# Expert-sorted dispatch of the mixture-of-experts stage: per-slot token index lists in DRAM in place of a sorted copy of the activations

A Trainium2 kernel in Tile, reviewed for correctness before it was run.

## The reference

~~~python
import numpy as np
import jax
import jax.numpy as jnp
def _softmax(x, axis=-1):
    return jax.nn.softmax(x, axis=axis)
def _gelu(x):
    return jax.nn.gelu(x, approximate=True)
def _silu(x):
    return jax.nn.silu(x)
def _sigmoid(x):
    return jax.nn.sigmoid(x)
def _layernorm(x, axis=-1, eps=1e-05):
    m = jnp.mean(x, axis=axis, keepdims=True)
    v = jnp.var(x, axis=axis, keepdims=True)
    return (x - m) / jnp.sqrt(v + eps)
def _scatter_add(tgt, idx, src, axis=0):
    return tgt.at[idx].add(src)
def _segment_sum(src, seg, n):
    return jax.ops.segment_sum(src, seg, n)
kernel_name = 'mk_flamingo_gated_d1_seqx_r4_7cdfb2'
def setup_inputs(seed: int=0):
    np.random.seed(seed)
    _w = jnp.asarray
    def _rec_inputs():
        import jax
        import jax.numpy as jnp
        _rk = jax.random.key(seed)
        x = -0.0002928 + 1 * jax.random.normal(jax.random.fold_in(_rk, 1), (8, 512, 256), jnp.float32)
        _lenS = 512 - jax.random.randint(jax.random.fold_in(_rk, 7), (8,), 0, max(1, 512 // 4) + 1, jnp.int32)
        _lenS2 = 512 - jax.random.randint(jax.random.fold_in(_rk, 8), (8,), 0, max(1, 512 // 4) + 1, jnp.int32)
        _ctx_512P = jax.random.normal(jax.random.fold_in(_rk, 11), (8, 16, 128), jnp.float32)
        _ctx_512c = jax.random.dirichlet(jax.random.fold_in(_rk, 511), 0.3 * jnp.ones((16,), jnp.float32), (8, 512))
        _ctx_512t = jnp.einsum('bsk,bkd->bsd', _ctx_512c, _ctx_512P)
        _ctx_512t = _ctx_512t * jax.lax.rsqrt(jnp.mean(jnp.square(_ctx_512t)) + 1e-12) * 0.953939
        ctx_512 = -1.52775e-05 + 0.999936 * (_ctx_512t + 0.3 * jax.random.normal(jax.random.fold_in(_rk, 611), (8, 512, 128), jnp.float32))
        _g = jax.random.normal(jax.random.fold_in(_rk, 9001), (2, 1), jnp.float32)
        _g = jnp.sign(_g) * jnp.maximum(jnp.abs(_g), 1.0) + (_g == 0) * 1.0
        g_xattn = _g[0]
        g_ffn = _g[1]
        return (x, ctx_512, g_xattn, g_ffn)
    x, ctx_512, g_xattn, g_ffn = _rec_inputs()
    def _L0_xattn_setup():
        import jax, jax.numpy as jnp
        import numpy as np
        NUM_HEADS = 16
        HEAD_DIM = 64
        Q_DIM = 256
        KV_DIM = 128
        INNER = NUM_HEADS * HEAD_DIM
        key = jax.random.key(seed)
        ks = jax.random.split(key, 7)
        B, N, M = (32, 128, 512)
        q = jax.random.normal(ks[0], (B, N, Q_DIM), dtype=jnp.float32)
        kv = jax.random.normal(ks[1], (B, M, KV_DIM), dtype=jnp.float32)
        Wq = jax.random.normal(ks[2], (Q_DIM, INNER), dtype=jnp.float32) / np.sqrt(Q_DIM)
        Wk = jax.random.normal(ks[3], (KV_DIM, INNER), dtype=jnp.float32) / np.sqrt(KV_DIM)
        Wv = jax.random.normal(ks[4], (KV_DIM, INNER), dtype=jnp.float32) / np.sqrt(KV_DIM)
        Wo = jax.random.normal(ks[5], (INNER, Q_DIM), dtype=jnp.float32) / np.sqrt(INNER)
        bo = jax.random.normal(ks[6], (Q_DIM,), dtype=jnp.float32) * 0.01
        return {'q': q, 'kv': kv, 'Wq': Wq, 'Wk': Wk, 'Wv': Wv, 'Wo': Wo, 'bo': bo}
    _L0_xattn_all = _L0_xattn_setup()
    _L0_xattn_in = {k: v for k, v in _L0_xattn_all.items() if k in ('Wq', 'Wk', 'Wv', 'Wo', 'bo')}
    del _L0_xattn_all
    def _L0_ffn_setup():
        import jax, jax.numpy as jnp
        import numpy as np
        TOP_K = 2
        N_EXPERTS = 8
        key = jax.random.key(seed)
        k1, k2, k3, k4 = jax.random.split(key, 4)
        B, C, L, O, E = (8, 1024, 256, 256, N_EXPERTS)
        scale = 1.0 / np.sqrt(L)
        return {'x': jax.random.normal(k1, (B, C, L), dtype=jnp.float32), 'gate_w': jax.random.normal(k2, (E, L), dtype=jnp.float32) * scale, 'expert_w': jax.random.normal(k3, (E, O, L), dtype=jnp.float32) * scale, 'expert_b': jax.random.normal(k4, (E, O), dtype=jnp.float32) * scale}
    _L0_ffn_all = _L0_ffn_setup()
    _L0_ffn_in = {k: v for k, v in _L0_ffn_all.items() if k in ('gate_w', 'expert_w', 'expert_b')}
    del _L0_ffn_all
    return {'x': x, 'ctx_512': ctx_512, 'g_xattn': g_xattn, 'g_ffn': g_ffn, 'L0_xattn_Wq': _L0_xattn_in['Wq'], 'L0_xattn_Wk': _L0_xattn_in['Wk'], 'L0_xattn_Wv': _L0_xattn_in['Wv'], 'L0_xattn_Wo': _L0_xattn_in['Wo'], 'L0_xattn_bo': _L0_xattn_in['bo'], 'L0_ffn_gate_w': _L0_ffn_in['gate_w'], 'L0_ffn_expert_w': _L0_ffn_in['expert_w'], 'L0_ffn_expert_b': _L0_ffn_in['expert_b']}
def reference(x, ctx_512, g_xattn, g_ffn, L0_xattn_Wq, L0_xattn_Wk, L0_xattn_Wv, L0_xattn_Wo, L0_xattn_bo, L0_ffn_gate_w, L0_ffn_expert_w, L0_ffn_expert_b):
    import jax
    import jax.numpy as jnp
    def _L0_xattn_ref(q, kv, Wq, Wk, Wv, Wo, bo):
        import jax, jax.numpy as jnp
        import numpy as np
        NUM_HEADS = 16
        HEAD_DIM = 64
        Q_DIM = 256
        KV_DIM = 128
        INNER = NUM_HEADS * HEAD_DIM
        B, N, _ = q.shape
        M = kv.shape[1]
        scale = HEAD_DIM ** (-0.5)
        qh = (q @ Wq).reshape(B, N, NUM_HEADS, HEAD_DIM).transpose(0, 2, 1, 3)
        kh = (kv @ Wk).reshape(B, M, NUM_HEADS, HEAD_DIM).transpose(0, 2, 1, 3)
        vh = (kv @ Wv).reshape(B, M, NUM_HEADS, HEAD_DIM).transpose(0, 2, 1, 3)
        scores = jnp.einsum('bhnd,bhmd->bhnm', qh, kh) * scale
        attn = jax.nn.softmax(scores, axis=-1)
        out = jnp.einsum('bhnm,bhmd->bhnd', attn, vh)
        out = out.transpose(0, 2, 1, 3).reshape(B, N, INNER)
        return out @ Wo + bo
    def _L0_ffn_ref(x, gate_w, expert_w, expert_b):
        import jax, jax.numpy as jnp
        import numpy as np
        TOP_K = 2
        N_EXPERTS = 8
        B, C, L = x.shape
        E, O, _ = expert_w.shape
        xt = x.reshape(-1, L)
        router_logits = jnp.einsum('tl,el->te', xt, gate_w)
        probs = jax.nn.softmax(router_logits.astype(jnp.float32), axis=-1)
        routing_weights, selected = jax.lax.top_k(probs, TOP_K)
        comb = jnp.sum(jax.nn.one_hot(selected, E, dtype=routing_weights.dtype) * routing_weights[..., None], axis=1)
        comb = comb.astype(x.dtype)
        out = jnp.zeros((xt.shape[0], O), dtype=x.dtype)
        for e in range(E):
            ye = xt @ expert_w[e].T + expert_b[e]
            out = out + ye * comb[:, e:e + 1]
        return out.reshape(B, C, O)
    x = x + jnp.tanh(g_xattn[0]) * _L0_xattn_ref(_layernorm(x, axis=-1), ctx_512, L0_xattn_Wq, L0_xattn_Wk, L0_xattn_Wv, L0_xattn_Wo, L0_xattn_bo)
    x = x + jnp.tanh(g_ffn[0]) * _L0_ffn_ref(_layernorm(x, axis=-1), L0_ffn_gate_w, L0_ffn_expert_w, L0_ffn_expert_b)
    return x
_drawn_inputs = setup_inputs
def setup_inputs(seed=0):
    import zlib
    import numpy as np
    out = dict(_drawn_inputs(seed))
    spreads = {}
    factors = {}
    for name, (base, spread) in spreads.items():
        noise = np.random.default_rng([zlib.crc32(name.encode()), seed]).standard_normal(out[name].shape)
        drawn = base * np.exp(spread * noise) if base else spread * noise
        out[name] = jnp.asarray(drawn.astype(out[name].dtype))
    for name, factor in factors.items():
        out[name] = (out[name] * factor).astype(out[name].dtype)
    return out
~~~

## The kernel before

This version passed the check below.

~~~python
from contextlib import ExitStack
import concourse.bass as bass
import concourse.tile as tile
from concourse import mybir
from concourse.bass import ts
from concourse.masks import make_identity, make_upper_triangular
from concourse._compat import with_exitstack
F32 = mybir.dt.float32
AF = mybir.ActivationFunctionType
ALU = mybir.AluOpType
AX = mybir.AxisListType
P = 128
LN_EPS = 1e-5
I32 = mybir.dt.int32
@with_exitstack
def kernel_body(
    ctx: ExitStack,
    tc: tile.TileContext,
    x: bass.AP,
    ctxT: bass.AP,
    g_xattn: bass.AP,
    g_ffn: bass.AP,
    wq: bass.AP,
    wk: bass.AP,
    wv: bass.AP,
    wo: bass.AP,
    bo: bass.AP,
    gate_wT: bass.AP,
    expert_wT: bass.AP,
    expert_b: bass.AP,
    out: bass.AP,
):
    nc = tc.nc
    B, N, D = x.shape
    _, C, M = ctxT.shape
    INNER = wq.shape[1]
    E, O = expert_b.shape
    HD = 64
    NP_ = INNER // P
    NT = N // P
    MT = M // P
    KD = D // P
    SCALE = HD ** -0.5
    assert C == P and O == D and M == 512 and N == 512
    const = ctx.enter_context(tc.tile_pool(name="const", bufs=1))
    xpool = ctx.enter_context(tc.tile_pool(name="xpool", bufs=3))
    work = ctx.enter_context(tc.tile_pool(name="work", bufs=2))
    single = ctx.enter_context(tc.tile_pool(name="single", bufs=1))
    qkp = ctx.enter_context(tc.tile_pool(name="qkp", bufs=2))
    vp = ctx.enter_context(tc.tile_pool(name="vp", bufs=2))
    aop = ctx.enter_context(tc.tile_pool(name="aop", bufs=NP_ - 2))
    ppool = ctx.enter_context(tc.tile_pool(name="ppool", bufs=4))
    ptp = ctx.enter_context(tc.tile_pool(name="ptp", bufs=2))
    xTp = ctx.enter_context(tc.tile_pool(name="xTp", bufs=1))
    moe = ctx.enter_context(tc.tile_pool(name="moe", bufs=2))
    wep = ctx.enter_context(tc.tile_pool(name="wep", bufs=2))
    comb = ctx.enter_context(tc.tile_pool(name="comb", bufs=2))
    plan_p = ctx.enter_context(tc.tile_pool(name="plan", bufs=1))
    dram = ctx.enter_context(tc.tile_pool(name="dram", bufs=1, space=bass.MemoryType.DRAM))
    route = ctx.enter_context(tc.tile_pool(name="route", bufs=1))
    small = ctx.enter_context(tc.tile_pool(name="small", bufs=4))
    ps_s = ctx.enter_context(tc.tile_pool(name="ps_s", bufs=2, space=bass.MemoryType.PSUM))
    ps_m = ctx.enter_context(tc.tile_pool(name="ps_m", bufs=4, space=bass.MemoryType.PSUM))
    xs, cts = {}, {}
    def load_batch(b):
        cts[b] = work.tile([P, M], F32, tag="ctxT", name=f"ctxT_{b}")
        nc.sync.dma_start(out=cts[b], in_=ctxT[b])
        xs[b] = xpool.tile([P, NT, D], F32, tag="x", name=f"x_{b}")
        nc.sync.dma_start(out=xs[b], in_=x[b].rearrange("(t p) d -> p t d", p=P))
    cts[0] = work.tile([P, M], F32, tag="ctxT", name="ctxT_0")
    xs[0] = xpool.tile([P, NT, D], F32, tag="x", name="x_0")
    wk_sb = const.tile([P, INNER], F32, name="wk_sb")
    wv_sb = const.tile([P, INNER], F32, name="wv_sb")
    wq_sb = const.tile([P, KD, INNER], F32, name="wq_sb")
    x_in, wq_in = x[0].rearrange("(t p) d -> p t d", p=P), wq.rearrange("(k p) i -> p k i", p=P)
    nc.sync.dma_start(out=xs[0][:, : NT // 2], in_=x_in[:, : NT // 2])
    nc.scalar.dma_start(out=xs[0][:, NT // 2 :], in_=x_in[:, NT // 2 :])
    nc.sync.dma_start(out=cts[0], in_=ctxT[0])
    nc.scalar.dma_start(out=wk_sb, in_=wk)
    nc.sync.dma_start(out=wq_sb[:, 0], in_=wq_in[:, 0])
    nc.scalar.dma_start(out=wq_sb[:, 1], in_=wq_in[:, 1])
    nc.sync.dma_start(out=wv_sb, in_=wv)
    gts = const.tile([P, 2], F32, name="gts")
    nc.scalar.dma_start(out=gts[:, 0:1], in_=g_xattn.partition_broadcast(P))
    nc.scalar.dma_start(out=gts[:, 1:2], in_=g_ffn.partition_broadcast(P))
    bo_bc = comb.tile([P, D], F32, tag="acc", name="bo_bc")
    nc.scalar.dma_start(out=bo_bc, in_=bo.partition_broadcast(P))
    wo_sb = const.tile([P, NP_, D], F32, name="wo_sb")
    gw_sb = const.tile([P, KD, E], F32, name="gw_sb")
    eb2 = const.tile([P, 2 * O], F32, name="eb2")
    tg = const.tile([P, 2], F32, name="tg")
    tgbo = const.tile([P, D], F32, name="tgbo")
    rev = const.tile([P, NT, E], F32, name="rev")
    cgs = [const.tile([P, NT, 32], F32, name=f"cg_{i}") for i in range(2)]
    GROUPS = [(0, 4), (4, B - 1)]
    CAP = 4 * N
    FAR = 1.0e6
    tri = const.tile([P, P], F32, name="tri")
    ones = const.tile([P, P], F32, name="ones")
    NL = 2 * 4 * NT + E
    lin = const.tile([P, NL], F32, name="lin")
    idx = const.tile([P, NL], F32, name="idx")
    thr = const.tile([P, CAP // P], F32, name="thr")
    eoff = const.tile([P, E], F32, name="eoff")
    itmp = const.tile([P, NL], I32, name="itmp")
    group_of = {b: g for g, (b0, b1) in enumerate(GROUPS) for b in range(b0, b1)}
    NTILES = [2 * (b1 - b0) * NT + E for b0, b1 in GROUPS]
    cnt, mks, addrs, wts = {}, {}, {}, {}
    xsort, ysort, x1d = {}, {}, {}
    for g, (b0, b1) in enumerate(GROUPS):
        nt_g = (b1 - b0) * NT
        cnt[g] = const.tile([P, E], F32, name=f"cnt_{g}")
        for k in range(2):
            mks[g, k] = const.tile([P, nt_g, E], F32, name=f"mk_{g}_{k}")
            addrs[g, k] = const.tile([P, nt_g], F32, name=f"addr_{g}_{k}")
            wts[g, k] = const.tile([P, nt_g], F32, name=f"wt_{g}_{k}")
        xsort[g] = dram.tile([E * CAP, D], F32, name=f"xsort_{g}")
        ysort[g] = dram.tile([NTILES[g] * P, O], F32, name=f"ysort_{g}")
        for b in range(b0, b1):
            x1d[b] = dram.tile([P, NT, D], F32, name=f"x1d_{b}")
    xgs = [const.tile([P, 2, D], F32, name=f"xg_{i}") for i in range(2)]
    ident = const.tile([P, P], F32, name="ident")
    mhalf = const.tile([P, NT], F32, name="mhalf")
    nc.gpsimd.memset(mhalf, -0.5)
    make_identity(nc, ident)
    def late_setup():
        nc.sync.dma_start(out=wo_sb, in_=wo.rearrange("(c p) d -> p c d", p=P))
        nc.sync.dma_start(out=gw_sb, in_=gate_wT.rearrange("(k p) e -> p k e", p=P))
        nc.gpsimd.memset(eb2, 0.0)
        for t in range(NT):
            nc.sync.dma_start(out=eb2[32 * t : 32 * t + E, ts(t % 2, O)], in_=expert_b)
        nc.scalar.activation(tg, gts, AF.Tanh)
        nc.gpsimd.tensor_scalar(tgbo, bo_bc, tg[:, 0:1], 1.0, ALU.mult, ALU.mult)
        for e in range(E):
            nc.gpsimd.memset(rev[:, :, e : e + 1], float(E - e))
        for cg in cgs:
            nc.gpsimd.memset(cg, 0.0)
    def sort_setup():
        make_upper_triangular(nc, tri, diag=False)
        nc.gpsimd.memset(ones, 1.0)
        nc.gpsimd.iota(itmp, pattern=[[P, NL]], base=0, channel_multiplier=1)
        nc.gpsimd.tensor_copy(lin, itmp)
        nc.gpsimd.iota(itmp, pattern=[[1, NL]], base=0, channel_multiplier=0)
        nc.gpsimd.tensor_copy(idx, itmp)
        nc.gpsimd.tensor_scalar(thr, idx[:, : CAP // P], float(P), 0.0, ALU.mult, ALU.add)
        nc.gpsimd.tensor_scalar(eoff, idx[:, :E], float(CAP), 0.0, ALU.mult, ALU.add)
        for g in range(len(GROUPS)):
            nc.gpsimd.memset(cnt[g], 0.0)
        for xg in xgs:
            nc.gpsimd.memset(xg, 0.0)
    def gate_wo(c):
        w = wo_sb[:, 2 * c : 2 * c + 2, :]
        nc.gpsimd.tensor_scalar(w, w, tg[:, 0:1], 1.0, ALU.mult, ALU.mult)
    def load_batch(b):
        cts[b] = work.tile([P, M], F32, tag="ctxT", name=f"ctxT_{b}")
        nc.sync.dma_start(out=cts[b], in_=ctxT[b])
        xs[b] = xpool.tile([P, NT, D], F32, tag="x", name=f"x_{b}")
        nc.sync.dma_start(out=xs[b], in_=x[b].rearrange("(t p) d -> p t d", p=P))
    lns, xTs = {}, {}
    def ln_stats(b, which, t):
        if t == 0:
            st = small.tile([P, NT, nc.vector.BN_STATS_DIM], F32, tag="st", name=f"st_{which}_{b}")
            mv = small.tile([P, NT, nc.vector.BN_AGGR_DIM], F32, tag="mv", name=f"mv_{which}_{b}")
            lns[which, b] = [st, mv]
        st, mv = lns[which, b]
        nc.vector.bn_stats(st[:, t, :], xs[b][:, t, :])
        nc.vector.bn_aggr(mv[:, t, :], st[:, t, :])
    def ln_rstd(b, which):
        mv = lns[which, b][1]
        ve = small.tile([P, NT], F32, tag="ve", name=f"ve_{which}_{b}")
        nc.vector.tensor_scalar_add(ve, mv[:, :, 1], LN_EPS)
        rstd = small.tile([P, NT], F32, tag="rstd", name=f"rstd_{which}_{b}")
        nc.gpsimd.tensor_tensor(rstd, ve, mhalf, ALU.pow)
        xn = single.tile([P, NT, D], F32, tag=f"xn_{which}", name=f"xn_{which}_{b}")
        lns[which, b] += [rstd, xn]
    def ln_apply(b, which, t):
        _, mv, rstd, xn = lns[which, b]
        nc.vector.tensor_scalar(
            xn[:, t, :], xs[b][:, t, :], mv[:, t, 0:1], rstd[:, t : t + 1],
            ALU.subtract, ALU.mult,
        )
    def ln_T(b, which):
        xn = lns[which, b][3]
        xT = xTp.tile([P, KD, N], F32, tag=which, name=f"xT_{which}_{b}")
        xTs[which, b] = xT
        for k in range(KD):
            tp = ps_m.tile([P, NT, P], F32, tag="m", name=f"lnT_{which}_{b}_{k}")
            for t in range(NT):
                nc.tensor.transpose(tp[:, t, :], xn[:, t, ts(k, P)], ident)
            nc.scalar.copy(xT[:, k, :], tp.rearrange("p t n -> p (t n)"))
    def add_bias(b):
        nc.gpsimd.tensor_tensor(
            xs[b], xs[b], tgbo.unsqueeze(1).to_broadcast([P, NT, D]), ALU.add
        )
    qs, ks, vs, probs, tts, pts, aos = {}, {}, {}, {}, {}, {}, {}
    def proj_v(b, g, h):
        if h == 0:
            vs[b, g] = vp.tile([P, MT, 2 * P], F32, tag="v", name=f"v_{b}_{g}")
        pv = ps_m.tile([P, 2, 2 * P], F32, tag="m", name=f"pv_{b}_{g}_{h}")
        for r in range(2):
            nc.tensor.matmul(
                pv[:, r, :], lhsT=cts[b][:, ts(2 * h + r, P)], rhs=wv_sb[:, ts(g, 2 * P)],
                start=True, stop=True,
            )
        nc.scalar.copy(vs[b, g][:, 2 * h : 2 * h + 2, :], pv)
    def proj_q(b, hp):
        q = qkp.tile([P, N], F32, tag="q", name=f"q_{b}_{hp}")
        pq = ps_m.tile([P, N], F32, tag="m", name=f"pq_{b}_{hp}")
        for k in range(KD):
            nc.tensor.matmul(
                pq, lhsT=wq_sb[:, k, ts(hp, P)], rhs=xTs["q", b][:, k, :],
                start=(k == 0), stop=(k == KD - 1),
            )
        nc.scalar.mul(q, pq, SCALE)
        qs[b, hp] = q
    def proj_k(b, hp):
        kt = qkp.tile([P, M], F32, tag="k", name=f"k_{b}_{hp}")
        pk = ps_m.tile([P, M], F32, tag="m", name=f"pk_{b}_{hp}")
        nc.tensor.matmul(pk, lhsT=wk_sb[:, ts(hp, P)], rhs=cts[b], start=True, stop=True)
        nc.scalar.copy(
            kt.rearrange("p (q r i) -> p q r i", q=4, r=MT),
            pk.rearrange("p (r q i) -> p q r i", q=4, r=MT),
        )
        ks[b, hp] = kt
    def scores(b, hp, nt):
        q, kt = qs[b, hp], ks[b, hp]
        sc = ps_s.tile([P, 2, M], F32, tag="s", name=f"sc_{b}_{hp}_{nt}")
        for j in range(2):
            nc.tensor.matmul(
                sc[:, j, :], lhsT=q[ts(j, HD), ts(nt, P)], rhs=kt[ts(j, HD), :],
                start=True, stop=True,
            )
        return sc
    def softmax(b, hp, nt, sc):
        u = f"{b}_{hp}_{nt}"
        nm = small.tile([P, 2], F32, tag="nm", name=f"nm_{u}")
        nc.vector.tensor_reduce(nm, sc, AX.X, ALU.max, negate=True)
        p = ppool.tile([P, 4, 2, P], F32, tag="p", name=f"p_{u}")
        ss = small.tile([P, 2], F32, tag="ss", name=f"ss_{u}")
        for j in range(2):
            nc.scalar.activation(
                p[:, :, j, :], sc[:, j, :].rearrange("p (q c) -> p q c", q=4), AF.Exp,
                bias=nm[:, j : j + 1], accum_out=ss[:, j : j + 1],
            )
        probs[b, hp, nt] = (p, ss)
    def normalise(b, hp, nt):
        p, ss = probs[b, hp, nt]
        rs = small.tile([P, 2], F32, tag="rs", name=f"rs_{b}_{hp}_{nt}")
        nc.vector.reciprocal(rs, ss)
        for j in range(2):
            nc.gpsimd.tensor_scalar(
                p[:, :, j, :], p[:, :, j, :], rs[:, j : j + 1], 1.0, ALU.mult, ALU.mult
            )
    def transposes(b, hp, nt):
        p, _ = probs.pop((b, hp, nt))
        if nt == 0:
            tts[b, hp] = ptp.tile([P, 4 * 2 * MT, NT, 32], F32, tag="tt", name=f"tt_{b}_{hp}")
        nc.vector.transpose(
            tts[b, hp][:, :, nt, :],
            p.rearrange("p q j c -> p (q j c)").rearrange("p (k l) -> p k l", l=32),
        )
    def exchange(b, hp):
        tt = tts.pop((b, hp)).rearrange("p (q k) t l -> p q (k t l)", q=4)
        pt = ptp.tile([P, 4, 2, MT, NT * 32], F32, tag="pt", name=f"pt_{b}_{hp}")
        pts[b, hp] = pt
        for q in range(4):
            for a in range(4):
                nc.sync.dma_start(
                    out=pt[ts(q, 32), a].rearrange("i j r n -> i (j r n)"),
                    in_=tt[ts(a, 32), q],
                )
    def values(b, hp):
        pt = pts.pop((b, hp))
        v = vs[b, hp // 2]
        ao = aop.tile([P, N], F32, tag="ao", name=f"ao_{b}_{hp}")
        aos[b, hp] = ao
        av = ps_m.tile([P, N], F32, tag="m", name=f"av_{b}_{hp}")
        for mt in range(MT):
            for j in range(2):
                c = (hp % 2) * P + j * HD
                nc.tensor.matmul(
                    av[ts(j, HD), :],
                    lhsT=v[:, mt, c : c + HD],
                    rhs=pt[:, :, j, mt, :],
                    start=(mt == 0), stop=(mt == MT - 1),
                )
        nc.scalar.copy(
            ao.rearrange("p (t a l) -> p a t l", a=4, l=32),
            av.rearrange("p (a t l) -> p a t l", a=4, l=32),
        )
    HC = NP_ // 2
    def out_proj(b, half, t):
        po = ps_m.tile([P, 512], F32, tag="m", name=f"po_{b}_{half}_{t}")[:, :D]
        for i in range(HC):
            c = half * HC + i
            nc.tensor.matmul(
                po, lhsT=aos[b, c][:, ts(t, P)], rhs=wo_sb[:, c, :],
                start=(i == 0), stop=(i == HC - 1),
            )
        nc.vector.tensor_tensor(xs[b][:, t, :], po, xs[b][:, t, :], ALU.add)
    rt = {}
    def bc(ap):
        return ap.unsqueeze(2).to_broadcast([P, NT, E])
    def te(tag, b, w=E, dt=F32, n=1):
        sh = [P] + ([n] if n > 1 else []) + [NT] + ([w] if w > 1 else [])
        return route.tile(sh, dt, tag=tag, name=f"{tag}_{b}")
    def logits(b):
        xT = xTs["f", b]
        pl = ps_m.tile([P, 512], F32, tag="m", name=f"pl_{b}")[:, : NT * E]
        for t in range(NT):
            for k in range(KD):
                nc.tensor.matmul(
                    pl[:, ts(t, E)], lhsT=xT[:, k, ts(t, P)], rhs=gw_sb[:, k, :],
                    start=(k == 0), stop=(k == KD - 1),
                )
        lg = te("lg", b)
        nc.vector.tensor_copy(lg.rearrange("p t e -> p (t e)"), pl)
        rt[b] = lg
    def route1(b):
        lg = rt[b]
        m1 = te("m1", b, 1)
        nc.vector.tensor_reduce(m1, lg, AX.X, ALU.max)
        d1 = te("d1", b)
        nc.vector.tensor_tensor(d1, lg, bc(m1), ALU.subtract)
        ex = te("ex", b)
        nc.scalar.activation(ex, d1, AF.Exp)
        key = te("key", b)
        nc.vector.scalar_tensor_tensor(key, d1, 0.0, rev, ALU.is_equal, ALU.mult)
        km = te("km", b, 1)
        nc.vector.tensor_reduce(km, key, AX.X, ALU.max)
        mk1 = te("mk1", b)
        nc.vector.tensor_tensor(mk1, key, bc(km), ALU.is_equal)
        rt[b] = (d1, ex, mk1)
    def route2(b):
        d1, ex, mk1 = rt[b]
        d2 = te("d2", b)
        nc.vector.scalar_tensor_tensor(d2, mk1, -3.0e38, d1, ALU.mult, ALU.add)
        m2 = te("m2", b, 1)
        nc.vector.tensor_reduce(m2, d2, AX.X, ALU.max)
        eq2 = te("eq2", b)
        nc.vector.tensor_tensor(eq2, d2, bc(m2), ALU.is_equal)
        key2 = te("key2", b)
        nc.vector.tensor_tensor(key2, eq2, rev, ALU.mult)
        km2 = te("km2", b, 1)
        nc.vector.tensor_reduce(km2, key2, AX.X, ALU.max)
        mk2 = te("mk2", b)
        nc.vector.tensor_tensor(mk2, key2, bc(km2), ALU.is_equal)
        mk = te("mk", b)
        nc.vector.tensor_tensor(mk, mk1, mk2, ALU.add)
        rt[b] = (ex, mk, mk1, mk2)
    def route3(b):
        ex, mk, mk1, mk2 = rt[b]
        se = te("se", b, 1)
        nc.vector.tensor_reduce(se, ex, AX.X, ALU.add)
        rse = te("rse", b, 1)
        nc.vector.reciprocal(rse, se)
        pr = te("pr", b)
        nc.vector.tensor_tensor(pr, ex, bc(rse), ALU.mult)
        cg = cgs[b % 2]
        nc.vector.scalar_tensor_tensor(
            cg[:, :, :E], pr, tg[:, 1:2], mk, ALU.mult, ALU.mult
        )
        rt[b] = (cg, mk, mk1, mk2)
    def mine(t_, b):
        t0 = (b - GROUPS[group_of[b]][0]) * NT
        return t_[:, t0 : t0 + NT]
    def ranks(b):
        mk = rt[b][1].rearrange("p t e -> p (t e)")
        pr = ps_m.tile([P, 512], F32, tag="m", name=f"pr_{b}")[:, : 2 * NT * E]
        nc.tensor.matmul(pr[:, : NT * E], lhsT=tri, rhs=mk, start=True, stop=True)
        nc.tensor.matmul(pr[:, NT * E :], lhsT=ones, rhs=mk, start=True, stop=True)
        rt[b] += (pr.rearrange("p (s t e) -> p s t e", s=2, t=NT),)
    def places(b):
        cg, _, mk1, mk2, pr = rt[b]
        g = group_of[b]
        pos = te("pos", b)
        for t in range(NT):
            nc.vector.tensor_tensor(pos[:, t], pr[:, 0, t], cnt[g], ALU.add)
            nc.vector.tensor_tensor(cnt[g], pr[:, 1, t], cnt[g], ALU.add)
        nc.vector.tensor_tensor(
            pos, pos, eoff.unsqueeze(1).to_broadcast([P, NT, E]), ALU.add
        )
        ai = te("ai", b, 1, I32, 2)
        for k, mk in enumerate((mk1, mk2)):
            nc.vector.tensor_copy(mine(mks[g, k], b), mk)
            pm = te("pm", b)
            nc.vector.tensor_tensor(pm, mk, pos, ALU.mult)
            nc.vector.tensor_reduce(mine(addrs[g, k], b), pm, AX.X, ALU.add)
            nc.vector.tensor_copy(ai[:, k], mine(addrs[g, k], b))
            wm = te("pm", b)
            nc.vector.tensor_tensor(wm, mk, cg[:, :, :E], ALU.mult)
            nc.vector.tensor_reduce(mine(wts[g, k], b), wm, AX.X, ALU.add)
        rt[b] = (cg, ai)
    scattered = {}
    def scatter(b, t):
        g = group_of[b]
        ai, xn = rt[b][1], lns["f", b][3]
        for k in range(2):
            i = nc.gpsimd.indirect_dma_start(
                out=xsort[g][:, :],
                out_offset=bass.IndirectOffsetOnAxis(ap=ai[:, k, t : t + 1], axis=0),
                in_=xn[:, t, :],
                in_offset=None,
            )
            scattered.setdefault(g, []).append(i)
    plans = {}
    def pt_(tag, g, w, dt=F32):
        return plan_p.tile([P] + w, dt, tag=tag, name=f"{tag}_{g}")
    def plan1(g):
        nt_e = pt_("nte", g, [E])
        cmp_ = pt_("cmp", g, [E, CAP // P])
        sh = [P, E, CAP // P]
        nc.vector.tensor_tensor(
            cmp_, cnt[g].unsqueeze(2).to_broadcast(sh), thr.unsqueeze(1).to_broadcast(sh),
            ALU.is_gt,
        )
        nc.vector.tensor_reduce(nt_e, cmp_, AX.X, ALU.add)
        first = pt_("first", g, [E])
        nc.vector.memset(first[:, 0:1], 0.0)
        for e in range(E - 1):
            nc.vector.tensor_tensor(
                first[:, e + 1 : e + 2], first[:, e : e + 1], nt_e[:, e : e + 1], ALU.add
            )
        shift, limit = pt_("shift", g, [E]), pt_("limit", g, [E])
        nc.vector.scalar_tensor_tensor(shift, first, -float(P), eoff, ALU.mult, ALU.add)
        nc.vector.tensor_tensor(limit, eoff, cnt[g], ALU.add)
        plans[g] = (first, shift, limit)
    def plan2(g):
        T = NTILES[g]
        first, shift, limit = plans[g]
        ge = pt_("ge", g, [NL, E + 1])[:, :T]
        nc.vector.memset(ge[:, :, E:], 0.0)
        nc.vector.tensor_tensor(
            ge[:, :, :E], idx[:, :T].unsqueeze(2).to_broadcast([P, T, E]),
            first.unsqueeze(1).to_broadcast([P, T, E]), ALU.is_ge,
        )
        ef, ei = pt_("ef", g, [NL])[:, :T], pt_("ei", g, [NL], I32)[:, :T]
        nc.vector.tensor_reduce(ef, ge, AX.X, ALU.add)
        nc.vector.tensor_scalar_add(ei, ef, -1.0)
        oh = pt_("oh", g, [NL, E])[:, :T]
        nc.vector.tensor_tensor(oh, ge[:, :, :E], ge[:, :, 1:], ALU.subtract)
        plans[g] = (shift, limit, ei, oh)
    def plan3(g):
        T = NTILES[g]
        shift, limit, ei, oh = plans[g]
        sh = [P, T, E]
        row, lim = pt_("row", g, [NL])[:, :T], pt_("lim", g, [NL])[:, :T]
        for dst, v in ((row, shift), (lim, limit)):
            om = pt_("om", g, [NL, E])[:, :T]
            nc.vector.tensor_tensor(om, oh, v.unsqueeze(1).to_broadcast(sh), ALU.mult)
            nc.vector.tensor_reduce(dst, om, AX.X, ALU.add)
        nc.vector.tensor_tensor(row, row, lin[:, :T], ALU.add)
        nc.vector.tensor_tensor(lim, row, lim, ALU.is_ge)
        rows = pt_("rows", g, [NL], I32)[:, :T]
        nc.vector.scalar_tensor_tensor(rows, lim, FAR, row, ALU.mult, ALU.add)
        plans[g] = (shift, ei, rows)
    def plan4(g):
        shift, ei, rows = plans[g]
        n = (GROUPS[g][1] - GROUPS[g][0]) * NT
        back = []
        for k in range(2):
            om = pt_("om", g, [NL, E])[:, :n]
            nc.vector.tensor_tensor(
                om, mks[g, k], shift.unsqueeze(1).to_broadcast([P, n, E]), ALU.mult
            )
            sm = pt_("sm", g, [NL])[:, :n]
            nc.vector.tensor_reduce(sm, om, AX.X, ALU.add)
            bk = pt_(f"back{k}", g, [NL], I32)[:, :n]
            nc.vector.tensor_tensor(bk, addrs[g, k], sm, ALU.subtract)
            back.append(bk)
        plans[g] = (ei, rows, back)
    NXG = len(xgs)
    wpair, xgT, ystored = {}, {}, {}
    def fetch(g, i):
        ei, rows, _ = plans[g]
        xg = xgs[i % NXG]
        for a in range(2):
            T = 2 * i + a
            r = nc.gpsimd.indirect_dma_start(
                out=xg[:, a, :], out_offset=None, in_=xsort[g][:, :],
                in_offset=bass.IndirectOffsetOnAxis(ap=rows[:, T : T + 1], axis=0),
                bounds_check=E * CAP - 1, oob_is_err=False,
            )
        w = wep.tile([P, 2, KD, O], F32, tag="w", name=f"w_{g}_{i}")
        for a in range(2):
            T = 2 * i + a
            e = nc.sync.value_load(ei[0:1, T : T + 1], min_val=0, max_val=E - 1)
            nc.sync.dma_start(
                out=w[:, a].rearrange("p k o -> p (k o)"),
                in_=expert_wT[bass.ds(e, 1)].rearrange("e p f -> p (e f)"),
            )
        wpair[g, i] = w
    def sorted_T(g, i):
        xg = xgs[i % NXG]
        tp = ps_m.tile([P, KD, 2, P], F32, tag="m", name=f"xgt_{g}_{i}")
        for a in range(2):
            for k in range(KD):
                nc.tensor.transpose(tp[:, k, a, :], xg[:, a, ts(k, P)], ident)
        xt = single.tile([P, KD, 2, P], F32, tag="xgT", name=f"xgT_{g}_{i}")
        nc.scalar.copy(xt, tp)
        xgT[g, i] = xt
    def sorted_mm(g, i):
        xt, w = xgT.pop((g, i)), wpair.pop((g, i))
        py = ps_m.tile([P, 2, O], F32, tag="m", name=f"py_{g}_{i}")
        for a in range(2):
            for k in range(KD):
                nc.tensor.matmul(
                    py[:, a, :], lhsT=xt[:, k, a, :], rhs=w[:, a, k, :],
                    start=(k == 0), stop=(k == KD - 1),
                )
        y = moe.tile([P, 2, O], F32, tag="y", name=f"y_{g}_{i}")
        nc.scalar.copy(y, py)
        nc.scalar.dma_start(
            out=ysort[g][2 * i * P : 2 * (i + 1) * P, :].rearrange("(a p) o -> p a o", p=P), in_=y
        )
    def keep_x1(b):
        nc.sync.dma_start(out=x1d[b], in_=xs[b])
    def combine(b, t):
        g = group_of[b]
        back = plans[g][2]
        c = (b - GROUPS[g][0]) * NT + t
        acc = comb.tile([P, D], F32, tag="acc", name=f"acc_{b}_{t}")
        nc.sync.dma_start(out=acc, in_=x1d[b][:, t, :])
        for k in range(2):
            yg = comb.tile([P, D], F32, tag=f"yg{k}", name=f"yg_{b}_{t}_{k}")
            nc.gpsimd.indirect_dma_start(
                out=yg, out_offset=None, in_=ysort[g][:, :],
                in_offset=bass.IndirectOffsetOnAxis(ap=back[k][:, c : c + 1], axis=0),
            )
            combs[b, t, k] = yg
        combs[b, t] = acc
    combs = {}
    def combine2(b, t):
        g = group_of[b]
        c = (b - GROUPS[g][0]) * NT + t
        acc = combs.pop((b, t))
        for k in range(2):
            nc.vector.scalar_tensor_tensor(
                acc, combs.pop((b, t, k)), wts[g, k][:, c : c + 1], acc, ALU.mult, ALU.add
            )
        nc.sync.dma_start(out=out[b, ts(t, P), :], in_=acc)
    def weights_T(b):
        pc = ps_m.tile([P, 512], F32, tag="m", name=f"pc_{b}")[:, :P]
        nc.tensor.transpose(pc, rt[b][0].rearrange("p t e -> p (t e)"), ident)
        cgT = work.tile([P, P], F32, tag="cgT", name=f"cgT_{b}")
        nc.scalar.copy(cgT, pc)
        xTs["c", b] = cgT
    def expert_bias(b):
        cgT = xTs.pop(("c", b))
        pbs = [ps_m.tile([P, 2, O], F32, tag="m", name=f"pb_{b}_{h}") for h in range(2)]
        for h in range(2):
            nc.tensor.matmul(
                pbs[h].rearrange("p a o -> p (a o)"),
                lhsT=cgT[ts(h, HD), :], rhs=eb2[ts(h, HD), :], start=True, stop=True,
            )
        for h in range(2):
            nc.vector.tensor_tensor(
                xs[b][:, 2 * h : 2 * h + 2, :], pbs[h], xs[b][:, 2 * h : 2 * h + 2, :], ALU.add
            )
    dense = {}
    def load_experts(b):
        we = ptp.tile([P, 4 * 2 * MT, NT, 32], F32, tag="tt", name=f"we_{b}")
        dense[b] = we.rearrange("p k t l -> p (k t l)").rearrange(
            "p (k f) -> p k f", k=KD
        )
        for k in range(KD):
            nc.sync.dma_start(
                out=dense[b][:, k].rearrange("p (e o) -> p e o", o=O),
                in_=expert_wT[:, :, ts(k, O)].rearrange("e p o -> p e o"),
            )
    def experts(b, t, e2):
        xT, acc, cg, we_sb = xTs["f", b], xs[b][:, t, :], rt[b][0], dense[b]
        pe = ps_m.tile([P, 2, O], F32, tag="m", name=f"pe_{b}_{t}_{e2}")
        for k in range(KD):
            nc.tensor.matmul(
                pe.rearrange("p a o -> p (a o)"),
                lhsT=xT[:, k, ts(t, P)], rhs=we_sb[:, k, ts(e2, 2 * O)],
                start=(k == 0), stop=(k == KD - 1),
            )
        for a in range(2):
            e = 2 * e2 + a
            nc.vector.scalar_tensor_tensor(
                acc, pe[:, a, :], cg[:, t, e : e + 1], acc, ALU.mult, ALU.add
            )
        if e2 == E // 2 - 1:
            nc.sync.dma_start(out=out[b, ts(t, P), :], in_=acc)
    NS = NP_ * NT // 2
    plan = {}
    def at(b, r, fn, *args):
        plan.setdefault(NS * b + r, []).append((fn, args))
    rank = [load_batch, sorted_mm, experts, proj_k, proj_q, expert_bias, proj_v, sorted_T]
    rank += [out_proj, weights_T, ln_T, logits, values, ln_stats, ln_rstd, ln_apply, add_bias]
    rank += [gate_wo, sort_setup, combine2, route1, route2, route3, ranks, places]
    rank += [plan1, plan2, plan3, plan4, scatter, fetch, combine, keep_x1, load_experts]
    for b in range(B):
        if b > 0:
            at(b, -11, load_batch, b)
            for t in range(NT):
                at(b, -10 + t // 2, ln_stats, b, "q", t)
            at(b, -8, ln_rstd, b, "q")
            for t in range(NT):
                at(b, -5, ln_apply, b, "q", t)
            at(b, -3, ln_T, b, "q")
            at(b, -4, add_bias, b)
            at(b, -2, proj_q, b, 0)
            at(b, -2, proj_k, b, 0)
        for hp in range(1, NP_):
            at(b, 2 * hp - 2, proj_q, b, hp)
            at(b, 2 * hp - 2, proj_k, b, hp)
        for g in range(NP_ // 2):
            for h in range(2):
                if b > 0 or g > 0:
                    at(b, 4 * g + 2 * h, proj_v, b, g, h)
        for hp in range(NP_):
            at(b, 2 * hp + 5, values, b, hp)
        for t in range(NT):
            at(b, 13 + t, out_proj, b, 0, t)
            at(b, 20 + t, out_proj, b, 1, t)
            at(b, 21 + t, ln_stats, b, "f", t)
            at(b, 25, ln_apply, b, "f", t)
        at(b, 24, ln_rstd, b, "f")
        at(b, 26, ln_T, b, "f")
        at(b, 27, logits, b)
        at(b, 28, route1, b)
        at(b, 29, route2, b)
        at(b, 30, route3, b)
        at(b, 31, weights_T, b)
        at(b, 32, expert_bias, b)
        if b in group_of:
            at(b, 30, ranks, b)
            at(b, 31, places, b)
            for t in range(NT):
                at(b, 32 + t // 2, scatter, b, t)
            at(b, 33, keep_x1, b)
        else:
            at(b, 19, load_experts, b)
            for i in range(NT * E // 2):
                at(b, 37 + i, experts, b, i // (E // 2), i % (E // 2))
    for g, (b0, b1) in enumerate(GROUPS):
        r = 32
        for i, fn in enumerate((plan1, plan2, plan3, plan4)):
            at(b1 - 1, r + i, fn, g)
        for i in range(NTILES[g] // 2):
            at(b1 - 1, r + 3 + i, fetch, g, i)
            at(b1 - 1, r + 5 + i, sorted_T, g, i)
            at(b1 - 1, r + 6 + i, sorted_mm, g, i)
        r += 6 + NTILES[g] // 2 + 1
        for i, (b, t) in enumerate((b, t) for b in range(b0, b1) for t in range(NT)):
            at(b1 - 1, r + i, combine, b, t)
            at(b1 - 1, r + 1 + i, combine2, b, t)
    at(0, 4, sort_setup)
    for c in range(NP_ // 2):
        at(0, 2 * c + 1, gate_wo, c)
    ctx.enter_context(tc.manual_schedule())
    for t in range(NT):
        ln_stats(0, "q", t)
    ln_rstd(0, "q")
    for t in range(NT):
        ln_apply(0, "q", t)
    proj_k(0, 0)
    ln_T(0, "q")
    proj_q(0, 0)
    proj_v(0, 0, 0)
    proj_v(0, 0, 1)
    late_setup()
    add_bias(0)
    def units(s):
        b, r = divmod(s, NS)
        return [(b, r // 2, 2 * (r % 2) + i) for i in range(2)] if 0 <= b < B else []
    for s in range(max(plan) + 1):
        scs = [scores(*u) for u in units(s)]
        for u, sc in zip(units(s), scs):
            softmax(*u, sc)
        side = sorted(plan.get(s, []), key=lambda f: rank.index(f[0]))
        for fn, args in side:
            if fn in (load_batch, experts, sorted_mm):
                fn(*args)
        for i in range(2):
            if units(s - 1):
                u = units(s - 1)[i]
                transposes(*u)
                if u[2] == NT - 1:
                    exchange(*u[:2])
            if units(s):
                normalise(*units(s)[i])
        for fn, args in side:
            if fn not in (load_batch, experts, sorted_mm):
                fn(*args)
def kernel(**inputs):
    import numpy as np
    import concourse.bacc as bacc
    from concourse.bass_utils import run_bass_kernel_spmd
    a = {k: np.asarray(v) for k, v in inputs.items()}
    gate_w, expert_w = a["L0_ffn_gate_w"], a["L0_ffn_expert_w"]
    E, O, D = expert_w.shape
    ordered = {
        "x": a["x"],
        "ctxT": a["ctx_512"].transpose(0, 2, 1),
        "g_xattn": a["g_xattn"],
        "g_ffn": a["g_ffn"],
        "wq": a["L0_xattn_Wq"],
        "wk": a["L0_xattn_Wk"],
        "wv": a["L0_xattn_Wv"],
        "wo": a["L0_xattn_Wo"],
        "bo": a["L0_xattn_bo"],
        "gate_wT": gate_w.T,
        "expert_wT": expert_w.reshape(E, O, D // P, P).transpose(0, 3, 2, 1).reshape(E, P, -1),
        "expert_b": a["L0_ffn_expert_b"],
    }
    nc = bacc.Bacc("TRN2", target_bir_lowering=False, num_devices=1)
    arrays, args = {}, []
    for name, v in ordered.items():
        v = np.ascontiguousarray(v)
        arrays[f"in_{name}"] = v
        args.append(
            nc.dram_tensor(f"in_{name}", v.shape, mybir.dt.from_np(v.dtype), kind="ExternalInput").ap()
        )
    o = nc.dram_tensor("out_0", a["x"].shape, F32, kind="ExternalOutput").ap()
    with tile.TileContext(nc) as tc:
        kernel_body(tc, *args, o)
    r = run_bass_kernel_spmd(nc, [arrays], core_ids=[0])
    return r.results[0]["out_0"]
~~~

## The change

The earlier version scattered whole normalised token rows into an expert-sorted DRAM buffer and gathered them back tile by tile. This version stores the normalised rows once in token order (`xn_d`) and scatters only 4-byte token numbers into eight zeroed lists per group, so the scatters of one batch do not queue behind each other. The lists are loaded and summed, and a one-hot matmul picks the 128-slot block of each expert tile. The resulting row numbers drive a direct gather, and empty slots point at token 0, so the bounds check and the pre-zeroed gather buffers go away.

~~~diff
--- before.py
+++ after.py
@@ -93,33 +93,36 @@
     rev = const.tile([P, NT, E], F32, name="rev")
     cgs = [const.tile([P, NT, 32], F32, name=f"cg_{i}") for i in range(2)]
     GROUPS = [(0, 4), (4, B - 1)]
     CAP = 4 * N
-    FAR = 1.0e6
+    NJ = E * CAP // P
     tri = const.tile([P, P], F32, name="tri")
     ones = const.tile([P, P], F32, name="ones")
     NL = 2 * 4 * NT + E
-    lin = const.tile([P, NL], F32, name="lin")
+    lin = const.tile([P, NL], I32, name="lin")
     idx = const.tile([P, NL], F32, name="idx")
+    part = const.tile([P, 1], F32, name="part")
     thr = const.tile([P, CAP // P], F32, name="thr")
     eoff = const.tile([P, E], F32, name="eoff")
-    itmp = const.tile([P, NL], I32, name="itmp")
+    zero = const.tile([P, P], I32, name="zero")
+    assert NJ == P
     group_of = {b: g for g, (b0, b1) in enumerate(GROUPS) for b in range(b0, b1)}
     NTILES = [2 * (b1 - b0) * NT + E for b0, b1 in GROUPS]
     cnt, mks, addrs, wts = {}, {}, {}, {}
-    xsort, ysort, x1d = {}, {}, {}
+    xn_d, lists, ysort, x1d = {}, {}, {}, {}
     for g, (b0, b1) in enumerate(GROUPS):
         nt_g = (b1 - b0) * NT
         cnt[g] = const.tile([P, E], F32, name=f"cnt_{g}")
         for k in range(2):
             mks[g, k] = const.tile([P, nt_g, E], F32, name=f"mk_{g}_{k}")
             addrs[g, k] = const.tile([P, nt_g], F32, name=f"addr_{g}_{k}")
             wts[g, k] = const.tile([P, nt_g], F32, name=f"wt_{g}_{k}")
-        xsort[g] = dram.tile([E * CAP, D], F32, name=f"xsort_{g}")
+        xn_d[g] = dram.tile([nt_g * P, D], F32, name=f"xn_d_{g}")
+        for i in range(2 * NT):
+            lists[g, i] = dram.tile([E * CAP, 1], I32, name=f"list_{g}_{i}")
         ysort[g] = dram.tile([NTILES[g] * P, O], F32, name=f"ysort_{g}")
         for b in range(b0, b1):
             x1d[b] = dram.tile([P, NT, D], F32, name=f"x1d_{b}")
-    xgs = [const.tile([P, 2, D], F32, name=f"xg_{i}") for i in range(2)]
     ident = const.tile([P, P], F32, name="ident")
     mhalf = const.tile([P, NT], F32, name="mhalf")
     nc.gpsimd.memset(mhalf, -0.5)
     make_identity(nc, ident)
@@ -137,18 +140,23 @@
             nc.gpsimd.memset(cg, 0.0)
     def sort_setup():
         make_upper_triangular(nc, tri, diag=False)
         nc.gpsimd.memset(ones, 1.0)
-        nc.gpsimd.iota(itmp, pattern=[[P, NL]], base=0, channel_multiplier=1)
-        nc.gpsimd.tensor_copy(lin, itmp)
+        nc.gpsimd.memset(zero, 0)
+        itmp = plan_p.tile([P, NL], I32, tag="row", name="itmp")
         nc.gpsimd.iota(itmp, pattern=[[1, NL]], base=0, channel_multiplier=0)
         nc.gpsimd.tensor_copy(idx, itmp)
+        nc.gpsimd.iota(lin, pattern=[[P, NL]], base=0, channel_multiplier=1)
+        nc.gpsimd.tensor_copy(part, lin[:, 0:1])
         nc.gpsimd.tensor_scalar(thr, idx[:, : CAP // P], float(P), 0.0, ALU.mult, ALU.add)
         nc.gpsimd.tensor_scalar(eoff, idx[:, :E], float(CAP), 0.0, ALU.mult, ALU.add)
         for g in range(len(GROUPS)):
             nc.gpsimd.memset(cnt[g], 0.0)
-        for xg in xgs:
-            nc.gpsimd.memset(xg, 0.0)
+    def clear_lists(g):
+        for i in range(2 * NT):
+            nc.sync.dma_start(
+                out=lists[g, i].rearrange("(j l) o -> j (l o)", l=P), in_=zero
+            )
     def gate_wo(c):
         w = wo_sb[:, 2 * c : 2 * c + 2, :]
         nc.gpsimd.tensor_scalar(w, w, tg[:, 0:1], 1.0, ALU.mult, ALU.mult)
     def load_batch(b):
@@ -390,20 +398,31 @@
             wm = te("pm", b)
             nc.vector.tensor_tensor(wm, mk, cg[:, :, :E], ALU.mult)
             nc.vector.tensor_reduce(mine(wts[g, k], b), wm, AX.X, ALU.add)
         rt[b] = (cg, ai)
-    scattered = {}
+    def keep_xn(b):
+        g = group_of[b]
+        r0 = (b - GROUPS[g][0]) * N
+        nc.sync.dma_start(
+            out=xn_d[g][r0 : r0 + N, :].rearrange("(t p) d -> p t d", p=P), in_=lns["f", b][3]
+        )
     def scatter(b, t):
         g = group_of[b]
-        ai, xn = rt[b][1], lns["f", b][3]
+        c = (b - GROUPS[g][0]) * NT + t
         for k in range(2):
-            i = nc.gpsimd.indirect_dma_start(
-                out=xsort[g][:, :],
-                out_offset=bass.IndirectOffsetOnAxis(ap=ai[:, k, t : t + 1], axis=0),
-                in_=xn[:, t, :],
+            nc.gpsimd.indirect_dma_start(
+                out=lists[g, 2 * t + k][:, :],
+                out_offset=bass.IndirectOffsetOnAxis(ap=rt[b][1][:, k, t : t + 1], axis=0),
+                in_=lin[:, c : c + 1],
                 in_offset=None,
             )
-            scattered.setdefault(g, []).append(i)
+    def load_lists(g):
+        li = single.tile([P, 2 * NT, P], I32, tag="xn_f", name=f"li_{g}")
+        for i in range(2 * NT):
+            nc.sync.dma_start(
+                out=li[:, i, :], in_=lists[g, i].rearrange("(j l) o -> j (l o)", l=P)
+            )
+        plans[g, "li"] = li
     plans = {}
     def pt_(tag, g, w, dt=F32):
         return plan_p.tile([P] + w, dt, tag=tag, name=f"{tag}_{g}")
     def plan1(g):
@@ -420,15 +439,14 @@
         for e in range(E - 1):
             nc.vector.tensor_tensor(
                 first[:, e + 1 : e + 2], first[:, e : e + 1], nt_e[:, e : e + 1], ALU.add
             )
-        shift, limit = pt_("shift", g, [E]), pt_("limit", g, [E])
-        nc.vector.scalar_tensor_tensor(shift, first, -float(P), eoff, ALU.mult, ALU.add)
-        nc.vector.tensor_tensor(limit, eoff, cnt[g], ALU.add)
-        plans[g] = (first, shift, limit)
+        shift = pt_("shift", g, [E])
+        nc.vector.scalar_tensor_tensor(shift, eoff, 1.0 / P, first, ALU.mult, ALU.subtract)
+        plans[g] = (first, shift)
     def plan2(g):
         T = NTILES[g]
-        first, shift, limit = plans[g]
+        first, shift = plans[g]
         ge = pt_("ge", g, [NL, E + 1])[:, :T]
         nc.vector.memset(ge[:, :, E:], 0.0)
         nc.vector.tensor_tensor(
             ge[:, :, :E], idx[:, :T].unsqueeze(2).to_broadcast([P, T, E]),
@@ -438,49 +456,56 @@
         nc.vector.tensor_reduce(ef, ge, AX.X, ALU.add)
         nc.vector.tensor_scalar_add(ei, ef, -1.0)
         oh = pt_("oh", g, [NL, E])[:, :T]
         nc.vector.tensor_tensor(oh, ge[:, :, :E], ge[:, :, 1:], ALU.subtract)
-        plans[g] = (shift, limit, ei, oh)
+        plans[g] = (shift, ei, oh)
     def plan3(g):
         T = NTILES[g]
-        shift, limit, ei, oh = plans[g]
-        sh = [P, T, E]
-        row, lim = pt_("row", g, [NL])[:, :T], pt_("lim", g, [NL])[:, :T]
-        for dst, v in ((row, shift), (lim, limit)):
-            om = pt_("om", g, [NL, E])[:, :T]
-            nc.vector.tensor_tensor(om, oh, v.unsqueeze(1).to_broadcast(sh), ALU.mult)
-            nc.vector.tensor_reduce(dst, om, AX.X, ALU.add)
-        nc.vector.tensor_tensor(row, row, lin[:, :T], ALU.add)
-        nc.vector.tensor_tensor(lim, row, lim, ALU.is_ge)
+        shift, ei, oh = plans[g]
+        nc.vector.tensor_tensor(
+            oh, oh, shift.unsqueeze(1).to_broadcast([P, T, E]), ALU.mult
+        )
+        row = pt_("row", g, [NL])[:, :T]
+        nc.vector.tensor_reduce(row, oh, AX.X, ALU.add)
+        nc.vector.tensor_tensor(row, row, idx[:, :T], ALU.add)
+        sel = pt_("sel", g, [NL])[:, :T]
+        nc.vector.tensor_scalar(sel, row, part, 1.0, ALU.is_equal, ALU.mult)
+        la = pt_("la", g, [P])
+        nc.vector.tensor_reduce(
+            la, plans.pop((g, "li")).rearrange("p i l -> p l i"), AX.X, ALU.add
+        )
+        pr = ps_m.tile([P, 512], F32, tag="m", name=f"rows_{g}")[:, :T]
+        nc.tensor.matmul(pr, lhsT=la, rhs=sel, start=True, stop=True)
         rows = pt_("rows", g, [NL], I32)[:, :T]
-        nc.vector.scalar_tensor_tensor(rows, lim, FAR, row, ALU.mult, ALU.add)
+        nc.vector.tensor_copy(rows, pr)
         plans[g] = (shift, ei, rows)
     def plan4(g):
         shift, ei, rows = plans[g]
         n = (GROUPS[g][1] - GROUPS[g][0]) * NT
         back = []
         for k in range(2):
-            om = pt_("om", g, [NL, E])[:, :n]
+            om = pt_("oh", g, [NL, E])[:, :n]
             nc.vector.tensor_tensor(
                 om, mks[g, k], shift.unsqueeze(1).to_broadcast([P, n, E]), ALU.mult
             )
-            sm = pt_("sm", g, [NL])[:, :n]
+            sm = pt_("ef", g, [NL])[:, :n]
             nc.vector.tensor_reduce(sm, om, AX.X, ALU.add)
             bk = pt_(f"back{k}", g, [NL], I32)[:, :n]
-            nc.vector.tensor_tensor(bk, addrs[g, k], sm, ALU.subtract)
+            nc.vector.scalar_tensor_tensor(
+                bk, sm, -float(P), addrs[g, k], ALU.mult, ALU.add
+            )
             back.append(bk)
         plans[g] = (ei, rows, back)
-    NXG = len(xgs)
-    wpair, xgT, ystored = {}, {}, {}
+    wpair, xgT, xgs = {}, {}, {}
     def fetch(g, i):
         ei, rows, _ = plans[g]
-        xg = xgs[i % NXG]
+        xg = moe.tile([P, 2, D], F32, tag="xg", name=f"xg_{g}_{i}")
+        xgs[g, i] = xg
         for a in range(2):
             T = 2 * i + a
-            r = nc.gpsimd.indirect_dma_start(
-                out=xg[:, a, :], out_offset=None, in_=xsort[g][:, :],
+            nc.gpsimd.indirect_dma_start(
+                out=xg[:, a, :], out_offset=None, in_=xn_d[g][:, :],
                 in_offset=bass.IndirectOffsetOnAxis(ap=rows[:, T : T + 1], axis=0),
-                bounds_check=E * CAP - 1, oob_is_err=False,
             )
         w = wep.tile([P, 2, KD, O], F32, tag="w", name=f"w_{g}_{i}")
         for a in range(2):
             T = 2 * i + a
@@ -490,9 +515,9 @@
                 in_=expert_wT[bass.ds(e, 1)].rearrange("e p f -> p (e f)"),
             )
         wpair[g, i] = w
     def sorted_T(g, i):
-        xg = xgs[i % NXG]
+        xg = xgs.pop((g, i))
         tp = ps_m.tile([P, KD, 2, P], F32, tag="m", name=f"xgt_{g}_{i}")
         for a in range(2):
             for k in range(KD):
                 nc.tensor.transpose(tp[:, k, a, :], xg[:, a, ts(k, P)], ident)
@@ -590,9 +615,10 @@
         plan.setdefault(NS * b + r, []).append((fn, args))
     rank = [load_batch, sorted_mm, experts, proj_k, proj_q, expert_bias, proj_v, sorted_T]
     rank += [out_proj, weights_T, ln_T, logits, values, ln_stats, ln_rstd, ln_apply, add_bias]
     rank += [gate_wo, sort_setup, combine2, route1, route2, route3, ranks, places]
-    rank += [plan1, plan2, plan3, plan4, scatter, fetch, combine, keep_x1, load_experts]
+    rank += [clear_lists, scatter, plan1, plan2, load_lists, plan3, plan4, fetch, combine]
+    rank += [keep_xn, keep_x1, load_experts]
     for b in range(B):
         if b > 0:
             at(b, -11, load_batch, b)
             for t in range(NT):
@@ -626,8 +652,9 @@
         at(b, 30, route3, b)
         at(b, 31, weights_T, b)
         at(b, 32, expert_bias, b)
         if b in group_of:
+            at(b, 26, keep_xn, b)
             at(b, 30, ranks, b)
             at(b, 31, places, b)
             for t in range(NT):
                 at(b, 32 + t // 2, scatter, b, t)
@@ -637,18 +664,22 @@
             for i in range(NT * E // 2):
                 at(b, 37 + i, experts, b, i // (E // 2), i % (E // 2))
     for g, (b0, b1) in enumerate(GROUPS):
         r = 32
-        for i, fn in enumerate((plan1, plan2, plan3, plan4)):
-            at(b1 - 1, r + i, fn, g)
+        at(b1 - 1, r, plan1, g)
+        at(b1 - 1, r + 1, plan2, g)
+        at(b1 - 1, r + 1, load_lists, g)
+        at(b1 - 1, r + 2, plan3, g)
+        at(b1 - 1, r + 3, plan4, g)
         for i in range(NTILES[g] // 2):
             at(b1 - 1, r + 3 + i, fetch, g, i)
             at(b1 - 1, r + 5 + i, sorted_T, g, i)
             at(b1 - 1, r + 6 + i, sorted_mm, g, i)
         r += 6 + NTILES[g] // 2 + 1
         for i, (b, t) in enumerate((b, t) for b in range(b0, b1) for t in range(NT)):
             at(b1 - 1, r + i, combine, b, t)
             at(b1 - 1, r + 1 + i, combine2, b, t)
+        at(0, 10 + 4 * g, clear_lists, g)
     at(0, 4, sort_setup)
     for c in range(NP_ // 2):
         at(0, 2 * c + 1, gate_wo, c)
     ctx.enter_context(tc.manual_schedule())
~~~

## The check

The check is the build for the chip, then a run in the instruction-level simulator with its race detector on. The run must end, and the outputs must be finite and agree with the reference within bounds. The ways it can end:

A. it passes
B. a data race: two accesses to the same memory (SBUF, PSUM or DRAM) that nothing orders, a PSUM bank conflict among them
C. a semaphore race: a wait that different increments can meet, or an increment or clear that is not ordered with a wait and can change what the wait sees
D. deadlock or hang: instructions wait on each other for ever, whether the build finds the cycle, the simulator stops, or the run times out
E. NaN or inf turns up in an output or on the way
F. wrong values: finite, but they differ from the reference by more than the check allows
G. a read of memory that was never written or still holds another tile's data, or an access out of bounds
H. the build refuses the kernel: no space, an operand or instruction that the hardware rules do not allow, or a check of the builder such as low-precision accumulation
I. the chip stops the program with an error

## The review, before the run

The index arithmetic carries the most risk. N=512, NT=4, E=8 and CAP=2048, so NJ = 16384/128 = 128 and `assert NJ == P` holds.

**Token numbers.** `lin[p, c]` = 128c + p, and `scatter` uses c = (b-b0)*4 + t. `keep_xn` writes token t*128+p of batch b at row r0 + t*128 + p, which is also 128c + p. The two agree.

**Slot to block.** An address is e*2048 + rank, so its list row is j = 16e + rank//128 and its column l = rank%128. `shift` = eoff/128 - first, so `row` = 16e + T - first[e], the block of tile T. `sel[j, T]` is one-hot. `la.T @ sel` puts `la[j(T), l]` at partition l, column T, as `rows[:, T : T + 1]` needs.

**Surplus tiles.** These fall to expert 7. They hit an empty block, or j > 127 and no match. Either way the row is 0, which is in range, so dropping `bounds_check` is sound.

**Way back.** `bk` = -128*shift + addr = 128*first[e] + rank. This matches the `ysort` row written by `sorted_mm`.

**Numerics.** Each slot is written in at most one list, since `cnt[g]` runs across the batches and addresses are unique. The sum over eight lists is therefore one number of at most 2047. It is exact in fp32, through the fp32 matmul, and in the copy to I32. `la` is F32 although `li` is I32, so the add-reduction does not accumulate into a narrow type.

**Uninitialised reads.**
- Every list is cleared in full at steps 10 and 14, after `zero` is set at step 4.
- `li` is fully written by eight DMAs.
- `xn_d` has nt_g*P rows (2048 and 1536), all written by `keep_xn`.
- Both halves of each `xg` are gathered with valid rows, so the old memset is not needed.

**Ordering.**
- List traffic is clear (sync), scatter (gpsimd), load (sync), all on tracked DRAM tiles. At step 33 of batch b1-1 the rank list places `scatter` before `load_lists`, so the load follows the last scatters.
- Scatters of one batch go to eight different tiles. The same list is written again only by the next batch, as a tracked write after write.
- `keep_xn` at step 26 follows `ln_apply` at 25. The gathers start at 35.

**Slots.**
- `li` takes tag "xn_f": 8*128*4 = 4096 bytes, the same as 4*256*4. The last readers of the previous `xn` are the transposes and `keep_xn`, both at 26. `li` is written at 33 and read at 34. The next `xn_f` is written at relative step 41.
- `itmp` shares "row", is finished at step 4, and is not needed when `plan3` runs.
- `om` reuses "oh" after its last read in `plan3`. `sm` reuses "ef" after `plan2`.
- "xg" has two slots. `sorted_T(i-2)` and `fetch(i)` fall in the same step and `sorted_T` ranks first, so the slot is released before it is wanted.
- The "w" slot wait is unchanged.

**Deadlock.** `load_lists` holds the sync queue until the gpsimd scatters land. Those depend only on earlier work (`places` and older normalisation). PE waits for the row matmul's operands, which depend on vector and the list loads, again earlier in program order. No cycle appears.

**Space.** The const and plan pools shrink by about 576 bytes per partition. Removed are `itmp`, `om`, `lim`, `limit` and `sm`. Added are `zero`, `la`, `sel` and `part`. Four KiB of `xgs` becomes four KiB of "xg". PSUM still uses 4+4 banks, and `pr` takes one "m" bank.

**Engine rules.** GpSimd touches no PSUM; VectorE evacuates `pr`. The Trainium skill's DMA page ("DMA: Bandwidth & Descriptors") requires destination indices to be unique within one scatter. They are, because each scatter carries one choice k for 128 tokens with distinct ranks per expert.

**Python.** `plans` is assigned before `load_lists` runs, and all new functions are in `rank`. Nothing still refers to `FAR`, `NXG` or the old `xgs`.

The place that deserves the least trust is `plan3`. It passes the whole tile `part` as a scalar operand, reduces I32 into F32 through a strided view, and turns a matmul result into DMA row numbers. Each of these looks legal and exact.

A 89%, B 2%, C 1%, D 2%, E 0.5%, F 2%, G 1%, H 2%, I 0.5%.

Forecast: A

## The result

The version passed the check. It also gave the right result on a Trainium2 chip.

## An earlier try

An earlier version of this change was refused by the build:

~~~text
ValueError: Not enough space for pool "plan" with 12.84375 kb per partition, max_allocated=0 in MemoryType.SB. There was 9.8125 kb per partition left
  Pool allocated at kernel.py:58
  line 751, in kernel: kernel_body(tc, *args, o)
~~~

From that version to this one:

~~~diff
--- before.py
+++ after.py
@@ -416,7 +416,7 @@
                 in_offset=None,
             )
     def load_lists(g):
-        li = plan_p.tile([P, 2 * NT, P], I32, tag="li", name=f"li_{g}")
+        li = single.tile([P, 2 * NT, P], I32, tag="xn_f", name=f"li_{g}")
         for i in range(2 * NT):
             nc.sync.dma_start(
                 out=li[:, i, :], in_=lists[g, i].rearrange("(j l) o -> j (l o)", l=P)
@@ -469,10 +469,10 @@
         nc.vector.tensor_tensor(row, row, idx[:, :T], ALU.add)
         sel = pt_("sel", g, [NL])[:, :T]
         nc.vector.tensor_scalar(sel, row, part, 1.0, ALU.is_equal, ALU.mult)
-        li, lf = plans.pop((g, "li")), pt_("lf", g, [2 * NT, P])
-        nc.vector.tensor_copy(lf, li)
         la = pt_("la", g, [P])
-        nc.vector.tensor_reduce(la, lf.rearrange("p i l -> p l i"), AX.X, ALU.add)
+        nc.vector.tensor_reduce(
+            la, plans.pop((g, "li")).rearrange("p i l -> p l i"), AX.X, ALU.add
+        )
         pr = ps_m.tile([P, 512], F32, tag="m", name=f"rows_{g}")[:, :T]
         nc.tensor.matmul(pr, lhsT=la, rhs=sel, start=True, stop=True)
         rows = pt_("rows", g, [NL], I32)[:, :T]
~~~

## Why

The change passes because each stage of the new index path is ordered by a tracked tile, and every number on that path is a small exact integer.

**Clear, scatter, load.** `clear_lists` is planned at steps 10 and 14, long before the first `scatter` at step 32. At step 33 of a group's last batch, `rank` holds `clear_lists, scatter, plan1, plan2, load_lists`. The last scatters are therefore traced before the loads, and the loads wait for them. Had `load_lists` stood before `scatter`, the loads would have seen zeros for tiles t = 2 and 3 of that batch. The slots of those tokens would then have gathered token 0, giving finite wrong values (not run). Without `clear_lists`, the loads would have read DRAM that was never written (not run).

**The sum over eight lists.** `cnt[g]` runs on through all batches of a group, so one slot address is written in at most one list. The other seven lists hold zero there, and the reduction returns the token number. A slot that holds token 0 and an empty slot both read 0. This is harmless, because no `back` row points at an empty slot's result.

**Choosing the block.** The address is 2048e + rank, so the list row is 16e + rank//128. `shift` is `eoff`/128 − `first`, and `row` adds T, so `row` equals 16e + T − `first[e]`. The comparison with `part` gives a one-hot column. The matmul with `lhsT=la` then puts list column l on partition l, where the gather wants it. A sign slip would break the way back: `plan4` must multiply by −128, which gives 128·`first` + rank, the row that `sorted_mm` wrote. Surplus tiles meet an empty block or match no partition. Their row is 0, so the gather needs no bounds check.

**Exactness.** The largest token number is 2047. The Trainium skill's VectorE page says integer operands are converted to fp32 and are exact below 2^24. The reduction from I32 into the F32 tile `la` and the product with 1.0 stay far below that.

**The borrowed slot.** `li` shares tag "xn_f", which has one buffer. The last readers of the old `xn` are the transposes and `keep_xn`, both at step 26. `li` is filled at 33 and read at 34, and the next batch writes `xn` at relative step 41. Had `scatter` still read `xn`, as it did before the change, the slot would have been held until those scatters finished. Storing `xn` early through `keep_xn` frees it before the scatters, though the list loads wait for the scatters that wrote their lists in any case.

**Space, which the earlier try decides.** That try kept `li` and a float copy `lf` in the plan pool. Each takes 8·128·4 = 4096 bytes. The other plan tags sum to 4960 bytes, and 4960 + 8192 = 13152 bytes, exactly the 12.84375 kb of the message. The new form needs 4.84375 kb against the 9.8125 kb left. Dropping only `lf` would have left about 0.97 kb for the later pools. The tiles of `route` alone need more than 1.7 kb by count, so moving `li` was needed too (not run).

**Not settled.** Nothing printed shows whether any surplus tile reached a row above 127 with these inputs, or how full any expert became. No timing is given, so the effect of splitting the scatters over eight lists is unknown.

## On a chip

The scatters now write 4-byte elements to neighbouring DRAM addresses, and the Trainium skill's DMA page says that transfers below 512 B make the DMA engine read, modify and write. A simulator pass need not show whether neighbouring small writes of one scatter disturb each other on silicon. The reported right result on a Trainium2 chip answers this for the run that was made, and nothing shown covers other routings.

## The review in hindsight

The forecast was right. The deciding step was working the slot arithmetic through with numbers. It set the list row 16e + rank//128 against `row`, then followed surplus tiles to a harmless row 0, then checked `bk` against the row that `sorted_mm` writes. That closed wrong rows and out-of-range gathers together.

The second deciding step was reading the order inside one step from `rank`: "At step 33 of batch b1-1 the rank list places `scatter` before `load_lists`". The lifetime count for "xn_f" (26, 33, 34, 41) closed the slot that the earlier try had not yet borrowed.

The space estimate, a net saving of about 576 bytes, agrees with the tile sizes. It was the right thing to count, since the build refused the earlier try over space.

One line is thin: "The "w" slot wait is unchanged." The wait is unchanged, but the sync queue that holds it now also carries `keep_xn` of a later batch. Following that store would have closed the point: `sorted_mm`, which frees the slot, needs nothing queued behind the wait.

## What to carry to other kernels

When a sorted copy of data is replaced by index lists, follow one index the whole way: the number stored, the slot address, the block chosen, the gather row and the way back, including empty slots and surplus tiles. When a new tile borrows another tile's tag, list the last reader of the old tile and the first writer of the next one in step order. Sum the pool's bytes by tag before building: two 4 KiB staging tiles were enough to make the build refuse the earlier try.
